# A change to a kernel

A Trainium2 kernel in raw Bass. Each change is traced through the code before it is run; then its result is given, and at the end why.

## The inputs

The reference program's inputs, by name, type and shape:

~~~text
x: float32 [16, 64, 128]
cond_1024: float32 [16, 128]
ctx_1024: float32 [16, 64, 128]
L0_xcond_ln1_w: float32 [256, 128]
L0_xcond_ln1_b: float32 [256]
L0_xcond_ln2_w: float32 [256, 128]
L0_xcond_ln2_b: float32 [256]
L0_xcond_ln3_w: float32 [256, 128]
L0_xcond_ln3_b: float32 [256]
L0_xcond_qkv_w: float32 [384, 128]
L0_xcond_sa_out_w: float32 [128, 128]
L0_xcond_q_w: float32 [128, 128]
L0_xcond_k_w: float32 [128, 128]
L0_xcond_v_w: float32 [128, 128]
L0_xcond_ca_out_w: float32 [128, 128]
L0_xcond_ffn_w1: float32 [512, 128]
L0_xcond_ffn_b1: float32 [512]
L0_xcond_ffn_w2: float32 [128, 512]
L0_xcond_ffn_b2: float32 [128]
L1_xcond_W_mod: float32 [128, 768]
L1_xcond_b_mod: float32 [768]
L1_xcond_W_qkv: float32 [128, 384]
L1_xcond_b_qkv: float32 [384]
L1_xcond_W_proj: float32 [128, 128]
L1_xcond_b_proj: float32 [128]
L1_xcond_W_qc: float32 [128, 128]
L1_xcond_b_qc: float32 [128]
L1_xcond_W_kvc: float32 [128, 256]
L1_xcond_b_kvc: float32 [256]
L1_xcond_W_cproj: float32 [128, 128]
L1_xcond_b_cproj: float32 [128]
L1_xcond_W_mlp1: float32 [128, 512]
L1_xcond_b_mlp1: float32 [512]
L1_xcond_W_mlp2: float32 [512, 128]
L1_xcond_b_mlp2: float32 [128]
~~~

## The kernel

This version passes the check below. Parts that the changes do not touch are left out, as marked.

~~~python
from contextlib import ExitStack
import numpy as np
import concourse.bass as bass
from concourse import mybir
F32 = mybir.dt.float32
F32R = mybir.dt.float32r
ALU = mybir.AluOpType
ACT = mybir.ActivationFunctionType
AX = mybir.AxisListType
B, S, D = 16, 64, 128
H, HD = 16, 8
FF = 512
PAIRS = B // 2
FFC = FF // 128
SCALE = HD ** -0.5
EPS = {0: 1e-5, 1: 1e-6}
SELF0, CROSS0, FFN0, SELF1, CROSS1, FFN1 = range(6)
KINDS = [SELF0, CROSS0, FFN0, SELF1, CROSS1, FFN1]
LAYER = {SELF0: 0, CROSS0: 0, FFN0: 0, SELF1: 1, CROSS1: 1, FFN1: 1}
# ... lines 20 to 25 stand in the diff
    at = 0
    for name, n in (("q0", 128), ("k0", 128), ("qs0", 128), ("ks0", 128), ("v0", 128), ("o0", 128),
                    ("q1", 128), ("k1", 128), ("qs1", 128), ("ks1", 128), ("v1", 128), ("o1", 128),
                    ("w1_2", FF), ("w2_2", FF),
                    ("q3", 128), ("k3", 128), ("v3", 128), ("o3", 128),
                    ("q4", 128), ("k4", 128), ("v4", 128), ("o4", 128),
                    ("w1_5", FF), ("w2_5", FF)):
        W_COLS[name] = (at, at + n)
        at += n
    return at
W_N = _w_columns()
W_PARTS = [(0, W_COLS["o0"][1]), (W_COLS["q1"][0], W_COLS["o1"][1]), (W_COLS["w1_2"][0], W_COLS["w2_2"][1]),
           (W_COLS["q3"][0], W_COLS["o3"][1]), (W_COLS["q4"][0], W_COLS["o4"][1]),
           (W_COLS["w1_5"][0], W_COLS["w2_5"][1])]
V_LN = 0
V_MOD = 6
V_FB1 = 12
V_MB1 = 16
V_Q3, V_K3, V_Q4, V_K4 = 20, 21, 22, 23
# ... lines 45 to 55 stand in the diff
    ang = np.arange(S, dtype=np.float32)[:, None] * inv_freq[None, :]
    p = np.arange(128)
    c[:, C_COS:C_COS + S] = np.cos(ang).astype(np.float32).T[p % half]
    sign = np.where(p % HD < half, np.float32(-1), np.float32(1))[:, None]
    c[:, C_SIN:C_SIN + S] = sign * np.sin(ang).astype(np.float32).T[p % half]
    c[p, C_HP + (p // HD) % 8] = 1.0
    for b in range(2):
# ... lines 63 to 80 stand in the diff
def ffn_index(g):
    block, pair = divmod(g, PAIRS)
    return sum(k not in ATTN for k in KINDS[:block]) * PAIRS + (pair if KINDS[block] not in ATTN else 0)
def plain_index(g):
    block, pair = divmod(g, PAIRS)
    return sum(k in (SELF1, CROSS1) for k in KINDS[:block]) * PAIRS + (pair if KINDS[block] in (SELF1, CROSS1) else 0)
def rope_index(g):
    block, pair = divmod(g, PAIRS)
# ... lines 89 to 95 stand in the diff
        def ps(name, shape):
            return stack.enter_context(nc.psum_tensor(name, shape, F32))
        def sem(name):
            return stack.enter_context(nc.semaphore(name))
        x = sb("x", [128, PAIRS, D])
        ctx = sb("ctx", [128, PAIRS, D])
        ctxT = sb("ctxT", [D, PAIRS, 2, S])
        w = sb("w", [128, W_N])
        wmod = sb("wmod", [D, 6 * D])
        ln_w = sb("ln_w", [D, 6 * D])
# ... lines 106 to 111 stand in the diff
        mod_shift = sb("mod_shift", [D, 5, B])
        siluT = sb("siluT", [D, B])
        gate = sb("gate", [B, 2 * D])
        gate_rep = sb("gate_rep", [128, PAIRS, 2, D])
        brow = sb("brow", [1, 2, D])
        stats = sb("stats", [128, 2, 2, 6])
        mv = sb("mv", [128, 2, 2, 2])
        var = sb("var", [128, 2, 2])
        rstd = sb("rstd", [128, 2, 2])
        minus_half = sb("minus_half", [128, 1])
        z = sb("z", [128, 2, 2, D])
        xnT = sb("xnT", [D, 3, 2, 2, S])
# ... lines 124 to 137 stand in the diff
        T_ps = ps("T_ps", [128, 512])
        QK_ps = ps("QK_ps", [128, 512])
        VY_ps = ps("VY_ps", [128, 512])
        O_ps = ps("O_ps", [128, 512])
# ... lines 142 to 148 stand in the diff
        silu_done = sem("silu_done")
        mod_ps_done = sem("mod_ps_done")
        mod_ready = sem("mod_ready")
        rows_ps_done = sem("rows_ps_done")
        rows_ready = sem("rows_ready")
        gate_ps_done = sem("gate_ps_done")
        gate_ready = sem("gate_ready")
        sel_ready = sem("sel_ready")
        stats_done = sem("stats_done")
        mv_done = sem("mv_done")
        var_done = sem("var_done")
        rstd_done = sem("rstd_done")
        z_ready = sem("z_ready")
        t_done = sem("t_done")
        xn_ready = sem("xn_ready")
        qk_done = sem("qk_done")
        v_done = sem("v_done")
# ... lines 166 to 171 stand in the diff
        s_done = sem("s_done")
        max_done = sem("max_done")
        mt_done = sem("mt_done")
        mexp_ready = sem("mexp_ready")
        st_done = sem("st_done")
        p_ready = sem("p_ready")
        av_done = sem("av_done")
        rden_ready = sem("rden_ready")
        rep_done = sem("rep_done")
        rep_copied = sem("rep_copied")
        o_ready = sem("o_ready")
        h_done = sem("h_done")
        gelu_done = sem("gelu_done")
        y_done = sem("y_done")
        gated = sem("gated")
        x_ready = sem("x_ready")
        stored = sem("stored")
        def wt(name):
            a, b = W_COLS[name]
            return w[:, a:b]
        def kind(g):
            return KINDS[g // PAIRS]
        def steps():
            return range(-2, N_ITEMS + LAST_LAG)
        def valid(g):
            return 0 <= g < N_ITEMS
        def attn(g):
            return valid(g) and kind(g) in ATTN
        def ffn(g):
            return valid(g) and kind(g) not in ATTN
        def wait(eng, signal, count):
            if count > 0:
                eng.wait_ge(signal, count)
        MODS = {SELF0: 0, CROSS0: 1, FFN0: 2, SELF1: 3, FFN1: 4}
        def gated_before(g):
            block, pair = divmod(g, PAIRS)
            return sum(k in (SELF1, FFN1) for k in KINDS[:block]) * PAIRS + (pair if KINDS[block] in (SELF1, FFN1) else 0)
        def norms_before(g):
            return g + min(max(g - CROSS1 * PAIRS, 0), PAIRS)
        def attn_upto(g):
            return sum(i <= g for i in ATTN_ITEMS)
        block = stack.enter_context(nc.Block())
# ... lines 214 to 226 stand in the diff
                sp.dma_start(out_v[p], x[:, p, :]).then_inc(stored, 16)
# ... lines 228 to 234 stand in the diff
            pool.wait_ge(loaded["const"], 16)
            den = const[:, C_DEN:C_DEN + 64].rearrange("p (h c) -> p h c", c=8)
            for n in range(4):
# ... lines 238 to 265 stand in the diff
                    wait(pool, z_ready, norms_before(g - 1))
                for i in range(1 + (kind(g) == CROSS1)):
                    wait(pool, var_done, before + i + 1)
                    nc.gpsimd.tensor_tensor(rstd[:, g % 2, i:i + 1], var[:, g % 2, i:i + 1], minus_half[:],
                                            ALU.pow).then_inc(rstd_done, 1)
            for t in steps():
                if valid(t + 1):
                    invert_deviation(t + 1)
                if attn(t - 1):
                    if kind(t - 1) in ROPE:
                        rope_sum(t - 1)
                    spread_q(t - 1)
        @block.scalar
# ... lines 279 to 287 stand in the diff
                p = g % PAIRS
                wait(act, t_done, g + 1)
                if attn(g - 3):
                    wait(act, v_done, attention_index(g - 3) + 1)
                if ffn(g - 3):
                    wait(act, h_done, ffn_index(g - 3) + 1)
                if kind(g) == CROSS1:
                    nc.scalar.activation(xnT[:, g % 3].rearrange("p c b s -> p (c b s)"), T_ps[:, 0:256],
# ... lines 296 to 301 stand in the diff
                    i = nc.scalar.activation(xnT[:, g % 3, 0, b], T_ps[:, S * b:S * b + S], ACT.Identity,
# ... lines 303 to 322 stand in the diff
                    act.wait_ge(den_set, 8)
                wait(act, v_done, a + 1)
                wait(act, av_done, a - 3)
                for h2 in range(2):
                    half = slice(64 * h2, 64 * h2 + 64)
                    src = VY_ps[half, 0:128].rearrange("p (bg h d) -> p bg h d", bg=4, h=4)
                    dst = tiles_of_v(a % 4, half, h2)
                    i = nc.scalar.activation(dst, src, ACT.Identity)
                i.then_inc(v_ready, 1)
            def tiles_of_v(n, half, h2):
                flat = VM[half, n].rearrange("p b h c -> p (b h c)")
                base = flat[:, 32 * h2:32 * h2 + 1]
                return bass.AP(base.tensor, base.offset, [list(base.ap[0]), [288, 4], [80, 4], [1, 8]])
            def exponentials(g):
                a = attention_index(g)
                wait(act, st_done, a + 1)
# ... lines 339 to 344 stand in the diff
                wait(act, h_done, n + 1)
                if n >= 3:
                    wait(act, y_done, FFN_ITEMS[n - 3] + 1)
                for c in range(FFC):
                    i = nc.scalar.activation(hT[:, n % 3, c], S_ps[:, 128 * c:128 * c + 128], func,
                                             bias=vec[:, at + c:at + c + 1])
                i.then_inc(gelu_done, 1)
            for t in steps():
                if valid(t):
# ... lines 354 to 369 stand in the diff
                for k in range(3):
                    nc.vector.tensor_scalar(mod_scale[:, k], QK_ps[:, 32 * k:32 * k + 16], vec[:, 2 * k:2 * k + 1],
# ... lines 372 to 377 stand in the diff
                                            None, ALU.add).then_inc(mod_ready, 1)
                    nc.vector.tensor_scalar(mod_scale[:, k], QK_ps[:, at + 16:at + 32],
                                            vec[:, V_MOD + part + 1:V_MOD + part + 2],
                                            1.0, ALU.add, ALU.add).then_inc(mod_ready, 1)
            def set_rows():
                dve.wait_ge(rows_ps_done, 1)
                nc.vector.tensor_copy(gate[:], O_ps[0:16, 0:256]).then_inc(rows_ready, 1)
                nc.vector.tensor_copy(brow[:].rearrange("p a d -> p (a d)"), O_ps[0:1, 256:512]).then_inc(rows_ready, 1)
            def spread_gates(n):
                dve.wait_ge(gate_ps_done, n + 1)
                nc.vector.tensor_copy(gate_rep[:, 2 * n:2 * n + 2].rearrange("p n a d -> p (n a d)"),
                                      O_ps[:]).then_inc(gate_ready, 1)
            def sources(g):
                return [x] + [ctx] * (kind(g) == CROSS1)
            def statistics(g):
                p, before = g % PAIRS, norms_before(g)
                if g == 0:
                    dve.wait_ge(loaded["x"], 16)
                if g == CROSS1 * PAIRS:
                    dve.wait_ge(loaded["ctx"], 16)
                wait(dve, x_ready, g - PAIRS + 1)
                if g >= 2:
                    wait(dve, z_ready, norms_before(g - 1))
                for i, src in enumerate(sources(g)):
                    nc.vector.bn_stats(stats[:, g % 2, i], src[:, p]).then_inc(stats_done, 1)
                for i, src in enumerate(sources(g)):
                    dve.wait_ge(stats_done, before + i + 1)
                    nc.vector.bn_aggr(mv[:, g % 2, i], stats[:, g % 2, i]).then_inc(mv_done, 1)
                for i, src in enumerate(sources(g)):
                    dve.wait_ge(mv_done, before + i + 1)
                    nc.vector.tensor_scalar(var[:, g % 2, i:i + 1], mv[:, g % 2, i, 1:2], EPS[LAYER[kind(g)]], None,
                                            ALU.add).then_inc(var_done, 1)
            def normalise(g):
                p, before = g % PAIRS, norms_before(g)
                wait(dve, t_done, g - 1)
                for i, src in enumerate(sources(g)):
                    dve.wait_ge(rstd_done, before + i + 1)
                    nc.vector.tensor_scalar(z[:, g % 2, i], src[:, p], mv[:, g % 2, i, 0:1], rstd[:, g % 2, i:i + 1],
                                            ALU.subtract, ALU.mult).then_inc(z_ready, 1)
            def rope(g):
                r, a = rope_index(g), attention_index(g)
                wait(dve, qk_done, a + 1)
                wait(dve, qk_summed, r - 1)
                for at, table, dst in ((0, C_COS, t1), (256, C_SIN, t2)):
                    i = nc.vector.tensor_tensor(dst[:, r % 2].rearrange("p a b s -> p (a b) s"),
# ... lines 423 to 428 stand in the diff
                wait(dve, mt_done, a - 1)
                nc.vector.tensor_reduce(m[:, a % 2], S_ps[:].rearrange("p (h k) -> p h k", k=S), AX.X,
                                        ALU.max).then_inc(max_done, 1)
            def spread_maxima(g):
                a = attention_index(g)
# ... lines 434 to 440 stand in the diff
                wait(dve, av_done, a + 1)
                wait(dve, rep_done, a - 1)
# ... lines 443 to 457 stand in the diff
                wait(dve, y_done, g + 1)
                y = VY_ps[:, 256:384]
                if kind(g) in (SELF1, FFN1):
                    n = gated_before(g)
                    which = 0 if kind(g) == SELF1 else 1
                    nc.vector.tensor_tensor(gy[:, n % 2], y, gate_rep[:, p, which], ALU.mult).then_inc(gated, 1)
                    dve.wait_ge(gated, n + 1)
# ... lines 465 to 507 stand in the diff
                for n, (bv, o, r, part) in enumerate(((V_BV3, "o3", R_BP, 3), (V_BV4, "o4", R_BC, 4))):
                    pe.wait_ge(w_loaded[part], 16)
                    matmul(O_ps[0:1, 256 + 128 * n:384 + 128 * n], vec[:, bv:bv + 1], wt(o), last=False)
                    i = matmul(O_ps[0:1, 256 + 128 * n:384 + 128 * n], ones[:, 0:1], row[:, r:r + 128], first=False)
                i.then_inc(rows_ps_done, 1)
            def gates():
                pe.wait_ge(rows_ready, 2)
                for n in range(PAIRS // 2):
                    wait(pe, gate_ready, n)
# ... lines 517 to 523 stand in the diff
                wait(pe, xn_ready, g)
                wait(pe, mexp_ready, attn_upto(g - 4))
                n = 1 + (kind(g) == CROSS1)
                for i in range(n):
                    mm = nc.tensor.transpose(T_ps[:, 128 * i:128 * i + 128], z[:, g % 2, i], ident)
                mm.then_inc(t_done, 1)
            def turn_maxima(g):
                a = attention_index(g)
                wait(pe, max_done, a + 1)
                wait(pe, xn_ready, min(g + 4, N_ITEMS))
                nc.tensor.transpose(T_ps[0:16, 256:384], m[:, a % 2], ident).then_inc(mt_done, 1)
            def project(g):
                k, a, p = kind(g), attention_index(g), g % PAIRS
                pe.wait_ge(xn_ready, g + 1)
                if p == 0:
                    pe.wait_ge(w_loaded[k], 16)
# ... lines 540 to 545 stand in the diff
                      CROSS1: xnT[:, g % 3, 1].rearrange("p b s -> p (b s)")}[k]
                if k in ROPE:
                    wait(pe, roped, rope_index(g))
                else:
                    wait(pe, roped, 2 * PAIRS)
                    wait(pe, qk_copied, plain_index(g))
                parts = [("q", xin, 0), ("k", kv, 128)] + [("qs", xin, 256), ("ks", kv, 384)] * (k in ROPE)
                for name, rhs, at in parts:
                    i = matmul(QK_ps[:, at:at + 128], wt(f"{name}{k}"), rhs)
                i.then_inc(qk_done, 1)
                wait(pe, v_ready, a)
                wait(pe, x_ready, g - 4)
                for h2 in range(2):
                    for b in range(2):
                        i = matmul(VY_ps[64 * h2:64 * h2 + 64, 64 * b:64 * b + 64], kv[:, 64 * b:64 * b + 64],
                                   wt(f"v{k}")[:, 64 * h2:64 * h2 + 64])
                i.then_inc(v_done, 1)
# ... lines 563 to 580 stand in the diff
                wait(pe, mexp_ready, a + 1)
                wait(pe, p_ready, a)
                if a == 0:
# ... lines 584 to 591 stand in the diff
                a = attention_index(g)
# ... lines 593 to 599 stand in the diff
                        out = O_ps[0:72, 128 * G + 64 * b:128 * G + 64 * b + 64]
                        for hp4 in range(4):
                            hp = 4 * G + hp4
                            i = matmul(out, VM[:, a % 4, b, hp], P[:, a % 2, b, hp], hp4 == 0, hp4 == 3)
                i.then_inc(av_done, 1)
# ... lines 605 to 611 stand in the diff
                if g % PAIRS == 0:
                    pe.wait_ge(w_loaded[kind(g)], 16)
                wait(pe, max_done, attention_index(g))
                wait(pe, gelu_done, n)
                for c in range(FFC):
                    i = matmul(S_ps[:, 128 * c:128 * c + 128], wt(f"w1_{kind(g)}")[:, 128 * c:128 * c + 128],
                               xnT[:, g % 3, 0].rearrange("p b s -> p (b s)"))
# ... lines 619 to 624 stand in the diff
                if k in ATTN:
                    a = attention_index(g)
                    wait(pe, o_ready, a + 1)
                    i = matmul(y, oT[:, a % 2].rearrange("p b s -> p (b s)"), wt(f"o{k}"), last=k in ROPE)
                    bias = {SELF1: brow[:, 0], CROSS1: brow[:, 1]}.get(k)
                else:
                    n = ffn_index(g)
                    wait(pe, gelu_done, n + 1)
                    for c in range(FFC):
                        matmul(y, hT[:, n % 3, c], wt(f"w2_{k}")[:, 128 * c:128 * c + 128], c == 0, False)
# ... lines 635 to 647 stand in the diff
                if attn(t - 3):
# ... lines 649 to 654 stand in the diff
                    scores_by_query(t - 2)
                if ffn(t - 2):
# ... lines 657 to 664 stand in the diff
    def by_tiles(wt):
        return wt.reshape(2, 2, 4, HD, -1).transpose(1, 0, 2, 3, 4).reshape(D, -1)
    def chunks(wt):
        return wt.reshape(FFC, 128, D).transpose(1, 0, 2).reshape(128, FFC * D)
    def L0(name):
        return i["L0_xcond_" + name].T
    def L1(name):
        return i["L1_xcond_" + name]
    blocks = {"v0": L0("qkv_w")[:, 256:], "o0": by_tiles(L0("sa_out_w")), "v1": L0("v_w"), "o1": by_tiles(L0("ca_out_w")),
              "w1_2": L0("ffn_w1"), "w2_2": chunks(L0("ffn_w2")),
# ... lines 675 to 677 left out
    for n, (q, k) in enumerate(((L0("qkv_w")[:, :128], L0("qkv_w")[:, 128:256]), (L0("q_w"), L0("k_w")))):
        blocks.update({f"q{n}": q, f"k{n}": k, f"qs{n}": swapped(q), f"ks{n}": swapped(k)})
    return np.concatenate([blocks[name] for name in W_COLS], axis=1)
def _packed_vectors(i):
# ... lines 682 to 691 left out
    mod = i["L1_xcond_b_mod"].reshape(6, D)
    rows = [i["L0_xcond_ffn_b2"], i["L1_xcond_b_proj"], i["L1_xcond_b_cproj"], i["L1_xcond_b_mlp2"], mod[2], mod[5]]
    return np.stack(cols, axis=1), np.concatenate(rows)[None, :]
def kernel(**inputs):
    import concourse.bacc as bacc
    from concourse.bass_utils import run_bass_kernel_spmd
    i = {k: np.asarray(v) for k, v in inputs.items()}
    vec, row = _packed_vectors(i)
    ctx = i["ctx_1024"].reshape(B * S, D)
    arrays = {
        "x": i["x"].reshape(B * S, D),
        "ctx": ctx,
        "ctxT": ctx.T.reshape(D, PAIRS, 2, S),
        "condT": i["cond_1024"].T,
        "w": _packed_weights(i),
        "lnw": np.concatenate([i[f"L0_xcond_ln{n}_w"].T for n in (1, 2, 3)], axis=1),
# ... lines 708 to 714 stand in the diff
    for name, a in arrays.items():
        ins[f"in_{name}"] = np.ascontiguousarray(a)
        args.append(nc.dram_tensor(f"in_{name}", a.shape, F32, kind="ExternalInput").ap())
    args.append(nc.dram_tensor("out_x", (B * S, D), F32, kind="ExternalOutput").ap())
    build(nc, *args)
    r = run_bass_kernel_spmd(nc, [ins], core_ids=[0])
    return r.results[0]["out_x"].reshape(B, S, D)
~~~

## The check

Each version is built for the chip and then run in the instruction-level simulator with its race detector on. The run must end, and the outputs must be finite and agree with the reference within bounds. A version can fail by a data race, a semaphore race, a deadlock, NaN or inf, wrong values, a read of memory that it has not written, or a refusal by the build. The simulator fills memory that was never written with NaN and refuses most reads of bytes that still belong to an earlier tile. The race detector takes semaphore waits and drains, with what follows from them, as order. Queue order serves between TensorE's matmuls and transposes, except in the row-tile case below; on another engine it does not order a compute instruction's write after an earlier compute instruction's read, whatever the distance. It also counts as data races, when nothing orders them, two engines on one PSUM bank and 32-partition quadrant, reads included; two matmuls from different row tiles of one tiling mode into one bank and quadrant; and two Pool instructions in which different Q7 cores both read or both write the same 16 partitions, the cores being counted from each operand's start partition. A wait on an engine's compute instruction covers its earlier compute instructions. Most reads of SBUF or PSUM bytes last written under another tensor's name are refused, padding included.

## Change 1, to the kernel above

~~~diff
--- before.py
+++ after.py
@@ -20,6 +20,7 @@
 ATTN = (SELF0, CROSS0, SELF1, CROSS1)
 ROPE = (SELF0, CROSS0)
 N_ITEMS = len(KINDS) * PAIRS
+GATES_STEP = FFN0 * PAIRS + 6
 LAST_LAG = 5
 W_COLS = {}
 def _w_columns():
@@ -45,11 +46,11 @@
 V_BV3, V_BV4 = 24, 25
 V_N = 26
 R_FB2, R_BP, R_BC, R_MB2, R_GA, R_GM, R_N = 0, 128, 256, 384, 512, 640, 768
-C_ID, C_COS, C_SIN, C_HP = 0, 128, 192, 256
-C_NEG, C_SEL, C_REP, C_PAIR, C_ONES = 264, 268, 524, 588, 1612
-C_DEN, C_HALF, C_N = 1740, 1804, 1806
+C_ID, C_COS, C_SIN, C_HP, C_DEN, C_N = 0, 128, 192, 256, 264, 328
+F_NEG, F_SEL, F_REP, F_PAIR, F_ONES, F_N = 0, 4, 260, 324, 1348, 1476
 def _constants():
     c = np.zeros((128, C_N), np.float32)
+    f = np.zeros((16, F_N), np.float32)
     c[:, C_ID:C_ID + 128] = np.eye(128, dtype=np.float32)
     half = HD // 2
     inv_freq = (np.float32(1.0) / np.power(np.float32(10000.0), np.arange(half, dtype=np.float32) / half)).astype(np.float32)
@@ -63,18 +64,17 @@
         for j in range(4):
             for h2 in range(2):
                 r = b * 8 + j * 2 + h2
-                c[r, C_NEG + j] = -1.0
-                c[r, C_SEL + b * 128 + h2 * 64:C_SEL + b * 128 + h2 * 64 + 64] = 1.0
+                f[r, F_NEG + j] = -1.0
+                f[r, F_SEL + b * 128 + h2 * 64:F_SEL + b * 128 + h2 * 64 + 64] = 1.0
     for r in range(8):
-        c[r, C_REP + 8 * r:C_REP + 8 * r + 8] = 1.0
+        f[r, F_REP + 8 * r:F_REP + 8 * r + 8] = 1.0
     for b in range(B):
-        c[b, C_PAIR + b * S:C_PAIR + (b + 1) * S] = 1.0
-    c[:, C_ONES:C_ONES + 128] = 1.0
+        f[b, F_PAIR + b * S:F_PAIR + (b + 1) * S] = 1.0
+    f[:, F_ONES:] = 1.0
     for hp in range(8):
         c[:64, C_DEN + hp * 8 + hp % 4] = 1.0
         c[64:, C_DEN + hp * 8 + 4 + hp % 4] = 1.0
-    c[:64, C_HALF] = c[64:, C_HALF + 1] = 1.0
-    return c
+    return c, f
 def attention_index(g):
     block, pair = divmod(g, PAIRS)
     return sum(k in ATTN for k in KINDS[:block]) * PAIRS + (pair if KINDS[block] in ATTN else 0)
@@ -89,7 +89,7 @@
     return sum(k in ROPE for k in KINDS[:block]) * PAIRS + (pair if KINDS[block] in ROPE else 0)
 ATTN_ITEMS = [g for g in range(N_ITEMS) if KINDS[g // PAIRS] in ATTN]
 FFN_ITEMS = [g for g in range(N_ITEMS) if KINDS[g // PAIRS] not in ATTN]
-def build(nc, x_d, ctx_d, ctxT_d, condT_d, w_d, lnw_d, wmod_d, vec_d, row_d, const_d, out_d):
+def build(nc, x_d, ctx_d, ctxT_d, condT_d, w_d, lnw_d, wmod_d, vec_d, row_d, const_d, few_d, out_d):
     with ExitStack() as stack:
         def sb(name, shape, dt=F32):
             return stack.enter_context(nc.sbuf_tensor(name, shape, dt))
@@ -106,6 +106,7 @@
         vec = sb("vec", [D, V_N])
         row = sb("row", [1, R_N])
         const = sb("const", [128, C_N])
+        few = sb("few", [16, F_N])
         condT = sb("condT", [D, B])
         sel = sb("sel", [16, 2, 128], F32R)
         mod_scale = sb("mod_scale", [D, 5, B])
@@ -124,14 +125,15 @@
         t1 = sb("t1", [128, 2, 2, 2, S])
         t2 = sb("t2", [128, 2, 2, 2, S])
         qkT = sb("qkT", [128, 2, 2, 2, S])
-        QM = sb("QM", [128, 3, 2, 8, S])
-        K2 = sb("K2", [128, 3, 2, 2, S])
+        parts = sb("parts", [128, 2, 2, 2, 2, S], F32R)
+        QM = sb("QM", [128, 3, 2, 2, 8, S], F32R)
+        K2 = sb("K2", [128, 3, 2, 2, 2, S], F32R)
         VM = sb("VM", [128, 4, 2, 8, 72])
         m = sb("m", [128, 2, 16])
         mexp = sb("mexp", [16, 2, 4, 128], F32R)
         P = sb("P", [128, 2, 2, 8, S])
         rden = sb("rden", [8, 2, 256])
-        rep_sb = sb("rep_sb", [64, 2, 256])
+        rden_rows = sb("rden_rows", [64, 2, 256])
         oT = sb("oT", [128, 2, 2, S])
         hT = sb("hT", [128, 3, FFC, 128])
         gy = sb("gy", [128, 2, D])
@@ -142,7 +144,7 @@
         S_ps = ps("S_ps", [128, 1024])
         ST_ps = ps("ST_ps", [128, 1024])
         ident = const[:, C_ID:C_ID + 128]
-        loaded = {n: sem(f"loaded_{n}") for n in ("x", "ctx", "ctxT", "const", "vec", "mod", "row")}
+        loaded = {n: sem(f"loaded_{n}") for n in ("x", "ctx", "ctxT", "const", "few", "vec", "lnw", "mod", "row")}
         w_loaded = [sem(f"w_loaded_{n}") for n in range(len(W_PARTS))]
         zeroed = sem("zeroed")
         den_set = sem("den_set")
@@ -166,6 +168,8 @@
         roped = sem("roped")
         qk_summed = sem("qk_summed")
         qk_copied = sem("qk_copied")
+        high_ready = sem("high_ready")
+        rest_ready = sem("rest_ready")
         k2_ready = sem("k2_ready")
         qm_ready = sem("qm_ready")
         v_ready = sem("v_ready")
@@ -214,13 +218,14 @@
         @block.sync
         def _(sp):
             sp.dma_start(x[:], x_d.rearrange("(p t) d -> t p d", p=PAIRS)).then_inc(loaded["x"], 16)
-            sp.dma_start(const[:], const_d).then_inc(loaded["const"], 16)
-            sp.dma_start(w[:, W_PARTS[0][0]:W_PARTS[0][1]], w_d[:, W_PARTS[0][0]:W_PARTS[0][1]]).then_inc(w_loaded[0], 16)
-            sp.dma_start(ln_w[:], lnw_d).then_inc(loaded["mod"], 16)
-            sp.dma_start(wmod[:], wmod_d).then_inc(loaded["mod"], 16)
-            for n in range(1, len(W_PARTS)):
+            sp.dma_start(ln_w[:], lnw_d).then_inc(loaded["lnw"], 16)
+            for n in range(len(W_PARTS)):
                 a, b = W_PARTS[n]
                 sp.dma_start(w[:, a:b], w_d[:, a:b]).then_inc(w_loaded[n], 16)
+                if n == 1:
+                    sp.dma_start(ctxT[:], ctxT_d).then_inc(loaded["ctxT"], 16)
+            sp.dma_start(wmod[:], wmod_d).then_inc(loaded["mod"], 16)
+            sp.dma_start(ctx[:], ctx_d.rearrange("(p t) d -> t p d", p=PAIRS)).then_inc(loaded["ctx"], 16)
             out_v = out_d.rearrange("(p t) d -> p t d", p=PAIRS)
             for p in range(PAIRS):
                 sp.wait_ge(x_ready, (len(KINDS) - 1) * PAIRS + p + 1)
@@ -228,7 +233,7 @@
             sp.wait_ge(stored, 16 * PAIRS)
         @block.gpsimd
         def _(pool):
-            nc.gpsimd.memset(K2[:], 0.0).then_inc(zeroed, 1)
+            nc.gpsimd.memset(K2[:].bitcast(F32), 0.0).then_inc(zeroed, 1)
             nc.gpsimd.memset(VM[:], 0.0).then_inc(zeroed, 1)
             nc.gpsimd.memset(minus_half[:], -0.5).then_inc(zeroed, 1)
             pool.wait_ge(zeroed, 3)
@@ -238,28 +243,19 @@
                 for b in range(2):
                     nc.gpsimd.tensor_copy(VM[:, n, b, :, 64:72], den).then_inc(den_set, 1)
             hp_mask = const[:, C_HP:C_HP + 8].unsqueeze(2).broadcast_to([128, 8, S])
-            half_mask = const[:, C_HALF:C_HALF + 2].unsqueeze(2).broadcast_to([128, 2, S])
             def rope_sum(g):
                 r, a = rope_index(g), attention_index(g)
                 wait(pool, roped, r + 1)
-                wait(pool, qm_ready, 2 * (a - 1))
-                wait(pool, k2_ready, 2 * (r - 1))
+                wait(pool, rest_ready, a - 1)
                 nc.gpsimd.tensor_tensor(qkT[:, a % 2], t1[:, r % 2], t2[:, r % 2], ALU.add).then_inc(qk_summed, 1)
+            def spread_q(g):
+                a = attention_index(g)
                 wait(pool, st_done, a - 2)
-                wait(pool, qk_summed, r + 1)
-                for b in range(2):
-                    k = qkT[:, a % 2, 1, b, :].unsqueeze(1).broadcast_to([128, 2, S])
-                    nc.gpsimd.tensor_tensor(K2[:, a % 3, b], k, half_mask, ALU.mult).then_inc(k2_ready, 1)
-            def spread_q(g):
-                a = attention_index(g)
-                if kind(g) in ROPE:
-                    wait(pool, qk_summed, rope_index(g) + 1)
-                else:
-                    wait(pool, qk_copied, plain_index(g) + 1)
-                wait(pool, st_done, a - 2)
-                for b in range(2):
-                    q = qkT[:, a % 2, 0, b, :].unsqueeze(1).broadcast_to([128, 8, S])
-                    nc.gpsimd.tensor_tensor(QM[:, a % 3, b], q, hp_mask, ALU.mult).then_inc(qm_ready, 1)
+                for part, ready in ((0, high_ready), (1, rest_ready)):
+                    wait(pool, ready, a + 1)
+                    for b in range(2):
+                        q = parts[:, a % 2, part, 0, b, :].bitcast(F32).unsqueeze(1).broadcast_to([128, 8, S])
+                        nc.gpsimd.tensor_tensor(QM[:, a % 3, part, b], q, hp_mask, ALU.mult).then_inc(qm_ready, 1)
             def invert_deviation(g):
                 before = norms_before(g)
                 if g >= 2:
@@ -279,9 +275,9 @@
         def _(act):
             act.dma_start(condT[:], condT_d).then_inc(loaded["vec"], 16)
             act.dma_start(vec[:], vec_d).then_inc(loaded["vec"], 16)
+            act.dma_start(const[:], const_d).then_inc(loaded["const"], 16)
+            act.dma_start(few[:], few_d).then_inc(loaded["few"], 16)
             act.dma_start(row[:], row_d).then_inc(loaded["row"], 16)
-            act.dma_start(ctxT[:], ctxT_d).then_inc(loaded["ctxT"], 16)
-            act.dma_start(ctx[:], ctx_d.rearrange("(p t) d -> t p d", p=PAIRS)).then_inc(loaded["ctx"], 16)
             act.wait_ge(loaded["vec"], 32)
             nc.scalar.activation(siluT[:], condT[:], ACT.Silu).then_inc(silu_done, 1)
             def modulate(g):
@@ -296,6 +292,8 @@
                                          ACT.Identity).then_inc(xn_ready, 1)
                     return
                 if g == 0:
+                    act.wait_ge(mod_ready, 6)
+                if g == SELF1 * PAIRS:
                     act.wait_ge(mod_ready, 10)
                 k = MODS[kind(g)]
                 for b in range(2):
@@ -303,20 +301,35 @@
                                              scale=mod_scale[:, k, 2 * p + b:2 * p + b + 1],
                                              bias=mod_shift[:, k, 2 * p + b:2 * p + b + 1])
                 i.then_inc(xn_ready, 1)
-            def place_qk(g):
-                a, n = attention_index(g), plain_index(g)
-                bq, bk = {SELF1: (V_Q3, V_K3), CROSS1: (V_Q4, V_K4)}[kind(g)]
+            def add_qk_bias(g):
+                a = attention_index(g)
                 wait(act, qk_done, a + 1)
-                wait(act, qm_ready, 2 * (a - 1))
-                nc.scalar.activation(qkT[:, a % 2, 0].rearrange("p b s -> p (b s)"), QK_ps[:, 0:128], ACT.Identity,
-                                     bias=vec[:, bq:bq + 1])
+                wait(act, rest_ready, a - 1)
+                for n, bias in enumerate({SELF1: (V_Q3, V_K3), CROSS1: (V_Q4, V_K4)}[kind(g)]):
+                    i = nc.scalar.activation(qkT[:, a % 2, n].rearrange("p b s -> p (b s)"),
+                                             QK_ps[:, 128 * n:128 * n + 128], ACT.Identity, bias=vec[:, bias:bias + 1])
+                i.then_inc(qk_copied, 1)
+            def high_parts(g):
+                a = attention_index(g)
+                if kind(g) in ROPE:
+                    wait(act, qk_summed, rope_index(g) + 1)
+                else:
+                    wait(act, qk_copied, plain_index(g) + 1)
+                wait(act, qm_ready, 4 * (a - 1))
+                wait(act, k2_ready, a - 1)
+                nc.scalar.activation(parts[:, a % 2, 0].rearrange("p n b s -> p (n b s)"),
+                                     qkT[:, a % 2].rearrange("p n b s -> p (n b s)"), ACT.Identity).then_inc(high_ready, 1)
+            def place_k(g):
+                a = attention_index(g)
+                if a == 0:
+                    act.wait_ge(zeroed, 3)
+                wait(act, rest_ready, a + 1)
                 wait(act, st_done, a - 2)
                 for h2 in range(2):
                     half = slice(64 * h2, 64 * h2 + 64)
-                    i = nc.scalar.activation(K2[half, a % 3, :, h2, :],
-                                             QK_ps[half, 128:256].rearrange("p (b s) -> p b s", b=2), ACT.Identity,
-                                             bias=vec[half, bk:bk + 1])
-                i.then_inc(qk_copied, 1)
+                    i = nc.scalar.activation(K2[half, a % 3, :, :, h2, :], parts[half, a % 2, :, 1].bitcast(F32),
+                                             ACT.Identity)
+                i.then_inc(k2_ready, 1)
             def place_v(g):
                 a = attention_index(g)
                 if a == 0:
@@ -339,6 +352,11 @@
                 wait(act, av_done, a - 1)
                 nc.scalar.activation(P[:, a % 2].rearrange("p b h s -> p (b h s)"), ST_ps[:], ACT.Exp,
                                      scale=SCALE).then_inc(p_ready, 1)
+            def copy_inverses(g):
+                a = attention_index(g)
+                wait(act, rep_done, a + 1)
+                wait(act, o_ready, a - 1)
+                nc.scalar.activation(rden_rows[:, a % 2], O_ps[0:64, 256:512], ACT.Identity).then_inc(rep_copied, 1)
             def gelu(g):
                 n = ffn_index(g)
                 func, at = ((ACT.Gelu, V_FB1) if kind(g) == FFN0 else (ACT.Gelu_apprx_tanh, V_MB1))
@@ -354,16 +372,21 @@
                     modulate(t)
                 if attn(t - 1):
                     if kind(t - 1) not in ROPE:
-                        place_qk(t - 1)
+                        add_qk_bias(t - 1)
                     place_v(t - 1)
+                    high_parts(t - 1)
+                    place_k(t - 1)
                 if attn(t - 3):
                     exponentials(t - 3)
                 if ffn(t - 3):
                     gelu(t - 3)
+                if attn(t - 4):
+                    copy_inverses(t - 4)
         @block.vector
         def _(dve):
             dve.wait_ge(loaded["const"], 16)
-            nc.vector.tensor_copy(sel[:].rearrange("p b s -> p (b s)"), const[0:16, C_SEL:C_SEL + 256]).then_inc(sel_ready, 1)
+            dve.wait_ge(loaded["few"], 16)
+            nc.vector.tensor_copy(sel[:].rearrange("p b s -> p (b s)"), few[:, F_SEL:F_SEL + 256]).then_inc(sel_ready, 1)
             def set_modulation():
                 dve.wait_ge(mod_ps_done, 1)
                 dve.wait_ge(loaded["vec"], 32)
@@ -372,6 +395,8 @@
                                             1.0, ALU.add, ALU.add).then_inc(mod_ready, 1)
                     nc.vector.tensor_scalar(mod_shift[:, k], QK_ps[:, 32 * k + 16:32 * k + 32], vec[:, 2 * k + 1:2 * k + 2],
                                             None, ALU.add).then_inc(mod_ready, 1)
+            def set_modulation_dit():
+                dve.wait_ge(mod_ps_done, 2)
                 for k, part in ((3, 0), (4, 3)):
                     at = 96 + 32 * (k - 3)
                     nc.vector.tensor_scalar(mod_shift[:, k], QK_ps[:, at:at + 16], vec[:, V_MOD + part:V_MOD + part + 1],
@@ -423,6 +448,15 @@
                                                 QK_ps[:, at:at + 256].rearrange("p (a s) -> p a s", s=S),
                                                 const[:, table:table + S].unsqueeze(1).broadcast_to([128, 4, S]), ALU.mult)
                 i.then_inc(roped, 1)
+            def rest_parts(g):
+                a = attention_index(g)
+                wait(dve, high_ready, a + 1)
+                wait(dve, qm_ready, 4 * (a - 1))
+                wait(dve, k2_ready, a - 1)
+                nc.vector.tensor_tensor(parts[:, a % 2, 1].rearrange("p n b s -> p (n b s)"),
+                                        qkT[:, a % 2].rearrange("p n b s -> p (n b s)"),
+                                        parts[:, a % 2, 0].bitcast(F32).rearrange("p n b s -> p (n b s)"),
+                                        ALU.subtract).then_inc(rest_ready, 1)
             def row_maxima(g):
                 a = attention_index(g)
                 wait(dve, s_done, a + 1)
@@ -434,7 +468,7 @@
                 wait(dve, mt_done, a + 1)
                 wait(dve, st_done, a - 1)
                 nc.vector.tensor_tensor(mexp[:, a % 2], T_ps[0:16, 256:384].unsqueeze(1).broadcast_to([16, 4, 128]),
-                                        const[0:16, C_NEG:C_NEG + 4].unsqueeze(2).broadcast_to([16, 4, 128]),
+                                        few[:, F_NEG:F_NEG + 4].unsqueeze(2).broadcast_to([16, 4, 128]),
                                         ALU.mult).then_inc(mexp_ready, 1)
             def invert_sums(g):
                 a = attention_index(g)
@@ -443,15 +477,13 @@
                 nc.vector.reciprocal(rden[:, a % 2], O_ps[64:72, 0:256]).then_inc(rden_ready, 1)
             def divide(g):
                 a = attention_index(g)
-                wait(dve, rep_done, a + 1)
+                wait(dve, rep_copied, a + 1)
                 if a >= 2:
                     wait(dve, y_done, ATTN_ITEMS[a - 2] + 1)
-                nc.vector.tensor_copy(rep_sb[:, a % 2], O_ps[0:64, 256:512]).then_inc(rep_copied, 1)
-                dve.wait_ge(rep_copied, a + 1)
                 for G in range(2):
                     i = nc.vector.tensor_tensor(oT[64 * G:64 * G + 64, a % 2].rearrange("p b s -> p (b s)"),
                                                 O_ps[0:64, 128 * G:128 * G + 128],
-                                                rep_sb[:, a % 2, 128 * G:128 * G + 128], ALU.mult)
+                                                rden_rows[:, a % 2, 128 * G:128 * G + 128], ALU.mult)
                 i.then_inc(o_ready, 1)
             def add_residual(g):
                 p = g % PAIRS
@@ -465,43 +497,53 @@
                     y = gy[:, n % 2]
                 nc.vector.tensor_tensor(x[:, p], x[:, p], y, ALU.add).then_inc(x_ready, 1)
             for t in steps():
-                if t == 0:
+                if t == -1:
                     set_modulation()
+                if t == GATES_STEP:
+                    set_modulation_dit()
                     set_rows()
                     dve.wait_ge(rows_ready, 2)
                     for n in range(PAIRS // 2):
                         spread_gates(n)
                 if attn(t - 3):
                     row_maxima(t - 3)
+                if attn(t - 5):
+                    divide(t - 5)
+                if attn(t - 3):
                     spread_maxima(t - 3)
                 if valid(t - 1) and kind(t - 1) in ROPE:
                     rope(t - 1)
-                if attn(t - 4):
-                    invert_sums(t - 4)
-                    divide(t - 4)
-                if valid(t - 5):
-                    add_residual(t - 5)
                 if valid(t + 1):
                     normalise(t + 1)
                 if valid(t + 2):
                     statistics(t + 2)
+                if attn(t - 1):
+                    rest_parts(t - 1)
+                if attn(t - 4):
+                    invert_sums(t - 4)
+                if valid(t - 5):
+                    add_residual(t - 5)
         @block.tensor
         def _(pe):
             def matmul(out, lhsT, rhs, first=True, last=True):
                 return nc.tensor.matmul(out, lhsT, rhs, start=first, stop=last)
             def modulation():
-                pe.wait_ge(loaded["mod"], 32)
+                pe.wait_ge(loaded["lnw"], 16)
                 pe.wait_ge(loaded["vec"], 32)
-                pe.wait_ge(loaded["row"], 16)
-                pe.wait_ge(loaded["const"], 16)
+                for k in range(6):
+                    i = matmul(QK_ps[:, 16 * k:16 * k + 16], ln_w[:, 128 * k:128 * k + 128], condT[:])
+                i.then_inc(mod_ps_done, 1)
+            def modulation_dit():
+                pe.wait_ge(loaded["mod"], 16)
                 pe.wait_ge(silu_done, 1)
-                for k in range(6):
-                    matmul(QK_ps[:, 16 * k:16 * k + 16], ln_w[:, 128 * k:128 * k + 128], condT[:])
+                pe.wait_ge(roped, 2 * PAIRS)
                 for n, part in enumerate((0, 1, 3, 4)):
                     i = matmul(QK_ps[:, 96 + 16 * n:112 + 16 * n], wmod[:, 128 * part:128 * part + 128], siluT[:])
                 i.then_inc(mod_ps_done, 1)
             def rows():
-                ones = const[0:1, C_ONES:C_ONES + 128]
+                ones = few[0:1, F_ONES:F_ONES + 128]
+                pe.wait_ge(loaded["row"], 16)
+                pe.wait_ge(o_ready, 2 * PAIRS)
                 for n, (part, r) in enumerate(((2, R_GA), (5, R_GM))):
                     matmul(O_ps[0:16, 128 * n:128 * n + 128], siluT[:], wmod[:, 128 * part:128 * part + 128], last=False)
                     matmul(O_ps[0:16, 128 * n:128 * n + 128], ones[:, 0:16], row[:, r:r + 128], first=False)
@@ -517,7 +559,7 @@
                     for j in range(2):
                         p = 2 * n + j
                         i = matmul(O_ps[:, 256 * j:256 * j + 256],
-                                   const[0:16, C_PAIR + 128 * p:C_PAIR + 128 * p + 128], gate[:])
+                                   few[:, F_PAIR + 128 * p:F_PAIR + 128 * p + 128], gate[:])
                     i.then_inc(gate_ps_done, 1)
             def turn_input(g):
                 wait(pe, z_ready, norms_before(g) + 1 + (kind(g) == CROSS1))
@@ -540,6 +582,8 @@
                 if g == CROSS0 * PAIRS:
                     pe.wait_ge(loaded["ctxT"], 16)
                 if g == 0:
+                    pe.wait_ge(mod_ready, 6)
+                if g == SELF1 * PAIRS:
                     pe.wait_ge(mod_ready, 10)
                 xin = xnT[:, g % 3, 0].rearrange("p b s -> p (b s)")
                 kv = {SELF0: xin, SELF1: xin, CROSS0: ctxT[:, p].rearrange("p b s -> p (b s)"),
@@ -563,18 +607,15 @@
                 return i
             def scores_by_query(g):
                 a = attention_index(g)
-                wait(pe, qm_ready, 2 * (a + 1))
-                if kind(g) in ROPE:
-                    wait(pe, k2_ready, 2 * (rope_index(g) + 1))
-                else:
-                    wait(pe, qk_copied, plain_index(g) + 1)
+                wait(pe, qm_ready, 4 * (a + 1))
+                wait(pe, k2_ready, a + 1)
                 wait(pe, max_done, a)
                 wait(pe, gelu_done, ffn_index(g))
                 for b in range(2):
                     for j in range(4):
                         at = 512 * b + 128 * j
-                        i = matmul(S_ps[:, at:at + 128], QM[:, a % 3, b, 2 * j:2 * j + 2].rearrange("p h s -> p (h s)"),
-                                   K2[:, a % 3, b].rearrange("p h s -> p (h s)"))
+                        i = matmul(S_ps[:, at:at + 128], QM[:, a % 3, 0, b, 2 * j:2 * j + 2].rearrange("p h s -> p (h s)"),
+                                   K2[:, a % 3, 0, b].rearrange("p h s -> p (h s)"))
                 i.then_inc(s_done, 1)
             def scores_by_key(g):
                 a = attention_index(g)
@@ -584,8 +625,9 @@
                     pe.wait_ge(sel_ready, 1)
                 for b in range(2):
                     out = ST_ps[:, 512 * b:512 * b + 512]
-                    matmul(out, K2[:, a % 3, b].rearrange("p h s -> p (h s)"),
-                           QM[:, a % 3, b].rearrange("p h s -> p (h s)"), last=False)
+                    for n, (k_part, q_part) in enumerate(((0, 1), (1, 0), (0, 0))):
+                        matmul(out, K2[:, a % 3, k_part, b].rearrange("p h s -> p (h s)"),
+                               QM[:, a % 3, q_part, b].rearrange("p h s -> p (h s)"), n == 0, False)
                     i = matmul(out, sel[:, b], mexp[:, a % 2].rearrange("p j s -> p (j s)"), first=False)
                 i.then_inc(st_done, 1)
             def weigh_values(g):
@@ -593,7 +635,7 @@
                 wait(pe, p_ready, a + 1)
                 wait(pe, v_ready, a + 1)
                 wait(pe, o_ready, a)
-                if a == 0:
+                if g == SELF1 * PAIRS:
                     pe.wait_ge(gate_ready, PAIRS // 2)
                 for G in range(2):
                     for b in range(2):
@@ -605,7 +647,7 @@
             def spread_sums(g):
                 a = attention_index(g)
                 wait(pe, rden_ready, a + 1)
-                matmul(O_ps[0:64, 256:512], const[0:8, C_REP:C_REP + 64], rden[:, a % 2]).then_inc(rep_done, 1)
+                matmul(O_ps[0:64, 256:512], few[0:8, F_REP:F_REP + 64], rden[:, a % 2]).then_inc(rep_done, 1)
             def first_product(g):
                 n = ffn_index(g)
                 pe.wait_ge(xn_ready, g + 1)
@@ -619,6 +661,8 @@
                 i.then_inc(h_done, 1)
             def block_output(g):
                 k = kind(g)
+                if g == FFN0 * PAIRS:
+                    pe.wait_ge(loaded["row"], 16)
                 y = VY_ps[:, 256:384]
                 wait(pe, v_ready, attn_upto(g + 4))
                 wait(pe, x_ready, g)
@@ -635,13 +679,17 @@
                     r = R_FB2 if k == FFN0 else R_MB2
                     bias = row[:, r:r + 128]
                 if bias is not None:
-                    i = matmul(y, const[0:1, C_ONES:C_ONES + 128], bias, first=False)
+                    i = matmul(y, few[0:1, F_ONES:F_ONES + 128], bias, first=False)
                 i.then_inc(y_done, 1)
             modulation()
-            rows()
-            gates()
             for t in steps():
+                if t == GATES_STEP:
+                    modulation_dit()
+                    rows()
+                    gates()
                 if valid(t):
+                    if t == 0:
+                        pe.wait_ge(loaded["const"], 16)
                     turn_input(t)
                 if attn(t - 1):
                     project(t - 1)
@@ -649,6 +697,8 @@
                     turn_maxima(t - 3)
                 if attn(t - 4):
                     weigh_values(t - 4)
+                if valid(t - 5):
+                    block_output(t - 5)
                 if attn(t - 3):
                     scores_by_key(t - 3)
                 if attn(t - 2):
@@ -657,8 +707,6 @@
                     first_product(t - 2)
                 if attn(t - 4):
                     spread_sums(t - 4)
-                if valid(t - 5):
-                    block_output(t - 5)
 def _packed_weights(i):
     def swapped(wt):
         return wt.reshape(D, H, 2, HD // 2)[:, :, ::-1].reshape(D, D)
@@ -708,7 +756,8 @@
         "wmod": i["L1_xcond_W_mod"],
         "vec": vec,
         "row": row,
-        "const": _constants(),
+        "const": _constants()[0],
+        "few": _constants()[1],
     }
     nc = bacc.Bacc("TRN2", target_bir_lowering=False, num_devices=1)
     ins, args = {}, []
~~~

### Trace

1. Hunks in order.
- Constants split: `const` [128,328] and new `few` [16,1476]; `C_HALF` goes. `GATES_STEP` = 2*8+6 = 22.
- `QM`, `K2` become F32R with a part index; `parts` and `rden_rows` are new, `rep_sb` goes. Semaphores `few`, `lnw`, `high_ready`, `rest_ready` are added.
- SP and ACT loads are reordered; `mod` now counts `wmod` alone.
- Pool: `rope_sum` makes only `qkT`; `spread_q` fills `QM` from `parts`, four increments per item.
- ACT: `add_qk_bias`, `high_parts`, `place_k`, `copy_inverses` (O_ps to `rden_rows`).
- DVE: `set_modulation_dit`, `rest_parts`; `divide` moves to lag 5, `add_residual` to the end.
- PE: `modulation_dit`, `rows`, `gates` at step 22; three score products by key; `block_output` comes earlier.

2. Layout. C ends at 264+64 = 328. F: 4, 260, 324, 324+1024 = 1348, 1476. Row indices r reach 15, inside 16. The `arrays` keys end `row`, `const`, `few`, matching `build`'s arguments, and each takes its element of the tuple. In `project`, `parts = [...]` is a local list; no sharing with the buffer there. Space grows by QM 12 KiB, parts 4 KiB, K2 3 KiB, far from the limit given the printed buffers.

3. Who waits for `few`? DVE does, before `sel_ready`. PE's first read of `few` would be `spread_sums(0)` at t=4, after `scores_by_key(0)` at t=3 with `pe.wait_ge(sel_ready, 1)`; DVE's `few` wait precedes that increment. `row` is waited for at g=16 (t=21) and in `rows()`. `const` on PE is waited for at t=0. `lnw` and `vec` precede the first matmuls, `mod` and `silu_done` the later ones.

4. Modulation. First part: six matmuls in QK_ps columns 0:96, `mod_ps_done` 1, DVE gives 6 increments at t=-1. `project(0)` waits for 6, so QK_ps is free. Second part at t=22: PE waits `roped` 16 (item 15's rope ran at DVE t=16), writes columns 96:160, DVE gives 4 more. `project(24)` at t=25 and `modulate(24)` wait for 10. `wait_ge(mod_ps_done, 1)` cannot be met by the second increment, which follows all the ropes.

5. O_ps at t=22. `rows()` waits `o_ready` 16; `divide(15)` ran at DVE t=20 and itself waited `rep_copied` 16, so ACT's copy and DVE's earlier `invert_sums` are done. `gates()` follows `rows_ready` 2 and `gate_ready` n. `weigh_values(24)` waits `gate_ready` 4. DVE's later `gate_rep` read follows `y_done`, which follows PE's gate wait, so the DVE write-then-read has a semaphore chain.

6. `qkT`: is slot a%2 free? Writers wait `rest_ready` a-1, meaning `rest_parts(a-2)` is finished; that waited `high_ready` a-1, so ACT's read is finished too. At a=2 the count is 1, a=16: 15, a=31: 30. ACT's same-engine read in `high_parts` waits `qk_copied`. The count n+1 is incremented on the second bias activation and covers both.

7. `parts`: readers of slot a%2 are spread_q, place_k and rest_parts of a-2. `high_parts` waits `qm_ready` 4*(a-1) and `k2_ready` a-1; `place_k(a-2)` waited `rest_ready` a-1, so DVE's read of the high part is covered. `rest_parts` has the same two waits plus `high_ready` a+1, through which the `qkT` writer is ordered. For a=0,1 the slots are fresh and the counts nonpositive.

8. `K2`/`QM`, slot a%3: previous use a-3 ends with `st_done` a-2, and both writers wait for that. PE's `scores_by_query(a-3)` precedes that matmul on PE. The zeros: `place_k(0)` waits `zeroed` 3, and PE gets them through `k2_ready` 1. PE waits `qm_ready` 4*(a+1): both parts, both batches. Shapes: `K2[half, a%3, :, :, h2, :]` and `parts[half, a%2, :, 1]` are both [64,2,2,64].

9. Values. high + rest reproduces q and k closely; the key scores omit only rest by rest. Maxima come from high alone, but any shift cancels, since the denominator column in VM sums the same P. All four products in ST_ps use one group, start on n==0 and last on `sel`; each b has its own bank.

10. Is F32R legal? The memset goes through `bitcast(F32)` while matmuls read K2 as F32R; zero is exact. All nonzero data are written by instructions with F32R output, as `sel` and `mexp` already were. The Trainium skill does not say whether a build check objects to the F32 memset as a producer. This stays a residual risk.

11. O_ps per item. `weigh_values(a)` waits `o_ready` a; DVE inverts partitions 64:72; PE writes 0:64 columns 256:512 after `rden_ready`; ACT copies after `rep_done`; `divide` waits `rep_copied` a+1. The accesses go one after another, so no bank and quadrant is shared in time. `rden_rows[a%2]`: ACT waits `o_ready` a-1, i.e. divide(a-2). The move to ACT frees no earlier writer.

12. VY_ps. `block_output(t-5)` waits `v_ready` up to item t-1, and ACT's `place_v(t-1)` stands before `high_parts`, needing only `v_done` from `project(t-1)`, earlier on PE. The next V matmuls wait `x_ready` t-4, which `add_residual(t-5)` gives at DVE step t. ACT and DVE reads are thus apart.

13. Deadlock at a middle step t. DVE: row_maxima (s_done from t-1), divide(t-5) (ACT's copy at t-1), spread_maxima (PE turn_maxima, needing max_done and modulate(t)), rope, normalise (Pool's first act of step t), rest_parts (ACT high_parts, needing Pool rope_sum), invert_sums (PE weigh, needing divide, already past), add_residual (block_output). PE spread_sums needs rden_ready; ACT's last item needs rep_done. ACT place_k needs rest_parts, which needs nothing ACT does afterwards. No cycle. T_ps: turn_maxima still waits `xn_ready`, turn_input still waits `mexp_ready`.

14. Edges. At t=26 `scores_by_query(24)` needs gelu(23): ACT reaches it after place_k(25), whose rest_parts(25) at DVE t=26 needs no such score. At t=52 the last residual is step N_ITEMS+4, inside `steps()`. `statistics(t+2)` needs `x_ready` t-5, given at t-1 by `add_residual(t-6)`, so the move to the end blocks nothing. divide(39) is at t=44, before its block output on PE needs it.

15. Weighing: no race, cycle or wrong index was found. The riskiest new access is ACT's rewrite of `parts[a%2, 0]`, closed by the `qm_ready` and `k2_ready` waits in `high_parts`. What remains is a possible build objection to the F32 memset behind F32R matmuls. The forecast is a pass.

Verdict before the run: it passes the check (chance of passing: 84 in 100).

### Result

The version passed the check.

## Why change 1 passed

A near version was refused by the build:

~~~text
AssertionError: tensor_tensor: in0 and in1 cannot both be in PSUM; an instruction reads at most one non-scalar input from PSUM (copy one to SBUF first)
  line 757, in kernel: build(nc, *args)
  line 376, in build: @block.vector
  line 502, in _: divide(t - 5)
  line 475, in divide: i = nc.vector.tensor_tensor(oT[64 * G:64 * G + 64, a % 2].rearrange("p b s -> p (b s)"),
~~~

From that version to this one:

~~~diff
--- before.py
+++ after.py
@@ -134,4 +134,5 @@
         P = sb("P", [128, 2, 2, 8, S])
         rden = sb("rden", [8, 2, 256])
+        rden_rows = sb("rden_rows", [64, 2, 256])
         oT = sb("oT", [128, 2, 2, S])
         hT = sb("hT", [128, 3, FFC, 128])
@@ -182,4 +183,5 @@
         rden_ready = sem("rden_ready")
         rep_done = sem("rep_done")
+        rep_copied = sem("rep_copied")
         o_ready = sem("o_ready")
         h_done = sem("h_done")
@@ -351,4 +353,9 @@
                 nc.scalar.activation(P[:, a % 2].rearrange("p b h s -> p (b h s)"), ST_ps[:], ACT.Exp,
                                      scale=SCALE).then_inc(p_ready, 1)
+            def copy_inverses(g):
+                a = attention_index(g)
+                wait(act, rep_done, a + 1)
+                wait(act, o_ready, a - 1)
+                nc.scalar.activation(rden_rows[:, a % 2], O_ps[0:64, 256:512], ACT.Identity).then_inc(rep_copied, 1)
             def gelu(g):
                 n = ffn_index(g)
@@ -374,4 +381,6 @@
                 if ffn(t - 3):
                     gelu(t - 3)
+                if attn(t - 4):
+                    copy_inverses(t - 4)
         @block.vector
         def _(dve):
@@ -469,5 +478,5 @@
             def divide(g):
                 a = attention_index(g)
-                wait(dve, rep_done, a + 1)
+                wait(dve, rep_copied, a + 1)
                 if a >= 2:
                     wait(dve, y_done, ATTN_ITEMS[a - 2] + 1)
@@ -475,5 +484,5 @@
                     i = nc.vector.tensor_tensor(oT[64 * G:64 * G + 64, a % 2].rearrange("p b s -> p (b s)"),
                                                 O_ps[0:64, 128 * G:128 * G + 128],
-                                                O_ps[0:64, 256 + 128 * G:384 + 128 * G], ALU.mult)
+                                                rden_rows[:, a % 2, 128 * G:128 * G + 128], ALU.mult)
                 i.then_inc(o_ready, 1)
             def add_residual(g):
@@ -653,4 +662,6 @@
             def block_output(g):
                 k = kind(g)
+                if g == FFN0 * PAIRS:
+                    pe.wait_ge(loaded["row"], 16)
                 y = VY_ps[:, 256:384]
                 wait(pe, v_ready, attn_upto(g + 4))
~~~

The risky place is `divide`: the numerators lie in `O_ps[0:64, 128 * G:128 * G + 128]` and the spread inverses in `O_ps[0:64, 256:512]`. The near version gave both to one `nc.vector.tensor_tensor`, and the build refused: "in0 and in1 cannot both be in PSUM". The message states the rule. The Trainium skill's PSUM page agrees that a VectorE instruction may take at most one tensor input from PSUM, and adds that given two, the chip reads the second as zeros without an error.

The version that passed has ACT write `rden_rows[:, a % 2]` from `O_ps[0:64, 256:512]`, so `divide` has one PSUM input and one SBUF input. The code's waits keep the new hop ordered:
- `wait(act, rep_done, a + 1)` places the copy after the PE matmul.
- `wait(dve, rep_copied, a + 1)` places the division after the copy, so ACT and DVE do not share the bank at once.
- `wait(act, o_ready, a - 1)` frees the slot that `divide` of attention item a-2 read.

The kernel before the change met the same rule with DVE's own copy into `rep_sb`. The other risk, DVE's new `rest_parts`, has both inputs in SBUF (`qkT` and `parts`). The simulator pass settles nothing about a chip.

The trace in hindsight. The forecast was right. Step 11 decided most of it: it followed `rden_ready`, `rep_done`, `rep_copied` and `o_ready` through `O_ps` and found the slot of `rden_rows` free. It treated the copy as a matter of order only; no step said that the copy is needed because `divide` may read only one input from PSUM. One clause of step 12 is too narrow: `place_v` needs not only `v_done` but also `wait(act, av_done, a - 3)`, which a `weigh_values` of an earlier step gives, so its conclusion stands. The open doubt of step 10, whether the build objects to `nc.gpsimd.memset(K2[:].bitcast(F32), 0.0)` in front of F32R matmuls, is settled for this build by the pass. Step 2 formed no full space sum, and the build found room. No step rested on left-out lines or a guess.

To carry over. When a change moves or drops a PSUM-to-SBUF copy in front of a two-input VectorE instruction, check that at most one tensor input is still in PSUM, then check the copy's waits on its source, its reader and its slot.
